# Reordering score, projection and softmax work within each trip of the attention loop

A Trainium2 kernel in raw Bass for eight cores, reviewed for correctness before it was run.

## The reference

~~~python
import numpy as np
import jax
import jax.numpy as jnp
def _softmax(x, axis=-1):
    return jax.nn.softmax(x, axis=axis)
def _gelu(x):
    return jax.nn.gelu(x, approximate=True)
def _silu(x):
    return jax.nn.silu(x)
def _sigmoid(x):
    return jax.nn.sigmoid(x)
def _layernorm(x, axis=-1, eps=1e-5):
    m = jnp.mean(x, axis=axis, keepdims=True)
    v = jnp.var(x, axis=axis, keepdims=True)
    return (x - m) / jnp.sqrt(v + eps)
def _scatter_add(tgt, idx, src, axis=0):
    return tgt.at[idx].add(src)
def _segment_sum(src, seg, n):
    return jax.ops.segment_sum(src, seg, n)
kernel_name = 'mk_recurrent_d1_jaxref_1024_42da5b'
def setup_inputs(seed: int = 0):
    np.random.seed(seed)
    _w = jnp.asarray
    def _L0_attn_setup():
        import jax, jax.numpy as jnp
        import numpy as np
        DIM_IN, DIM_OUT, DIM_INNER = (1024, 1024, 512)
        key = jax.random.key(seed)
        k1, k2, k3, k4 = jax.random.split(key, 4)
        x = jax.random.normal(k1, (4, 2048, DIM_IN), dtype=jnp.float32)
        w_qkv = jax.random.uniform(k2, (DIM_INNER * 3, DIM_IN), dtype=jnp.float32, minval=-1.0, maxval=1.0) / np.sqrt(DIM_IN)
        w_out = jax.random.uniform(k3, (DIM_OUT, DIM_INNER), dtype=jnp.float32, minval=-1.0, maxval=1.0) / np.sqrt(DIM_INNER)
        b_out = jax.random.uniform(k4, (DIM_OUT,), dtype=jnp.float32, minval=-1.0, maxval=1.0) / np.sqrt(DIM_INNER)
        return {'x': x, 'w_qkv': w_qkv, 'w_out': w_out, 'b_out': b_out}
    _L0_attn_in = _L0_attn_setup()
    def _L0_ffn_setup():
        import jax, jax.numpy as jnp
        import numpy as np
        DIM = 1024
        HIDDEN = 3072
        SCALE = 1.0 / 127.0
        def _dequant(w_int, dtype):
            return w_int.astype(dtype) * jnp.asarray(SCALE, dtype)
        key = jax.random.key(seed)
        k_x, k_g, k_u, k_d = jax.random.split(key, 4)
        x = jax.random.normal(k_x, (4, 2048, DIM), dtype=jnp.float32)
        w_gate = jax.random.randint(k_g, (HIDDEN, DIM), -127, 128, dtype=jnp.int32)
        w_up = jax.random.randint(k_u, (HIDDEN, DIM), -127, 128, dtype=jnp.int32)
        w_down = jax.random.randint(k_d, (DIM, HIDDEN), -127, 128, dtype=jnp.int32)
        return {'x': x, 'w_gate': w_gate, 'w_up': w_up, 'w_down': w_down}
    _L0_ffn_in = _L0_ffn_setup()
    _d = {
        "L0_attn_x": _L0_attn_in["x"],
        "L0_attn_w_qkv": _L0_attn_in["w_qkv"],
        "L0_attn_w_out": _L0_attn_in["w_out"],
        "L0_attn_b_out": _L0_attn_in["b_out"],
        "L0_ffn_w_gate": _L0_ffn_in["w_gate"],
        "L0_ffn_w_up": _L0_ffn_in["w_up"],
        "L0_ffn_w_down": _L0_ffn_in["w_down"],
    }
    _x0 = _d["L0_attn_x"]
    _d["L0_attn_x"] = jax.random.normal(jax.random.fold_in(jax.random.key(seed), 1), (8, 2048, 1024), dtype=_x0.dtype)
    del _x0
    return _d
def reference(L0_attn_x, L0_attn_w_qkv, L0_attn_w_out, L0_attn_b_out, L0_ffn_w_gate, L0_ffn_w_up, L0_ffn_w_down):
    def _L0_attn_ref(x, w_qkv, w_out, b_out):
        import jax, jax.numpy as jnp
        import numpy as np
        DIM_IN, DIM_OUT, DIM_INNER = (1024, 1024, 512)
        scale = DIM_INNER ** (-0.5)
        qkv = jnp.einsum('bnd,ed->bne', x, w_qkv)
        q, k, v = jnp.split(qkv, 3, axis=-1)
        sim = jnp.einsum('bid,bjd->bij', q, k) * scale
        n = sim.shape[-1]
        causal = jnp.tril(jnp.ones((n, n), dtype=bool))
        sim = jnp.where(causal[None], sim, -jnp.finfo(sim.dtype).max)
        attn = jax.nn.softmax(sim, axis=-1)
        out = jnp.einsum('bij,bjd->bid', attn, v)
        return jnp.einsum('bnd,od->bno', out, w_out) + b_out
    def _L0_ffn_ref(x, w_gate, w_up, w_down):
        import jax, jax.numpy as jnp
        import numpy as np
        DIM = 1024
        HIDDEN = 3072
        SCALE = 1.0 / 127.0
        def _dequant(w_int, dtype):
            return w_int.astype(dtype) * jnp.asarray(SCALE, dtype)
        wg = _dequant(w_gate, x.dtype)
        wu = _dequant(w_up, x.dtype)
        wd = _dequant(w_down, x.dtype)
        gate = jnp.einsum('bsd,hd->bsh', x, wg)
        up = jnp.einsum('bsd,hd->bsh', x, wu)
        h = jax.nn.silu(gate) * up
        return jnp.einsum('bsh,dh->bsd', h, wd)
    x = L0_attn_x
    xn = _layernorm(x, axis=-1)
    s = _L0_attn_ref(xn, L0_attn_w_qkv, L0_attn_w_out, L0_attn_b_out)
    g = _silu(_L0_ffn_ref(xn, L0_ffn_w_gate, L0_ffn_w_up, L0_ffn_w_down))
    x = x + s * g
    return x
~~~

## The kernel before

This version passed the check below.

Parts that the change does not touch are left out, as marked.

~~~python
import math
import contextlib
import numpy as np
import concourse.bass as bass
import concourse.mybir as mybir
import concourse.bass_utils as _bu
from concourse.bass_utils import run_bass_kernel_spmd
F32 = mybir.dt.float32
FP16 = mybir.dt.float16
I32 = mybir.dt.int32
AF = mybir.ActivationFunctionType
ALU = mybir.AluOpType
AX = mybir.AxisListType
T = 2048
D = 1024
DQ = 512
HID = 3072
NT = T // 128
KD = D // 128
KQ = DQ // 128
EPS = 1e-5
C_ATT = 1.0 / math.sqrt(DQ)
C127 = 1.0 / 127.0
C127SQ = 1.0 / (127.0 * 127.0)
NEG = -1.0e30
SA = 64.0
SP = 16.0
SG = 1.0 / 16.0
SD = 64.0
SH = 1.0 / 512.0
ENGINES = ("sy", "gp", "te", "ve", "se")
A11, A12, A22, S1, S2, S3, S4 = range(7)
LEFT = {1: A11, 2: A12, 3: S4, 4: A22, 5: S1, 6: S2, 7: S3}
B11, B12, B21, B22 = range(4)
T1, T2, T3, N4 = range(4)
RIGHT = {1: ("b", B11), 2: ("b", B21), 3: ("b", B22), 4: ("t", N4),
         5: ("t", T1), 6: ("t", T2), 7: ("t", T3)}
NTB = 4
NCELL = 6
CELL_STEPS = [("g", 1), ("g", 6), ("g", 5), ("u", 1), ("u", 6), ("u", 5), ("g", 2),
              ("g", 3), ("g", 7), ("u", 2), ("u", 3), ("u", 7), ("g", 4), ("u", 4)]
DOWN_STEPS = [1, 6, 5, 7, 3, 4, 2]
NSLOT = NCELL * len(CELL_STEPS) + NCELL * len(DOWN_STEPS)
NGRP = NSLOT // 2
RING = 11
# ... lines 46 to 74 left out
def build_program():
    nc = bass.Bass("TRN2", target_bir_lowering=False)
    x_d = nc.dram_tensor("x", [T, D], F32, kind="ExternalInput")
    wqkvT_d = nc.dram_tensor("wqkvT", [D, 3 * DQ], F32, kind="ExternalInput")
    woutT_d = nc.dram_tensor("woutT", [DQ, D], F32, kind="ExternalInput")
    brow_d = nc.dram_tensor("brow", [1, D], F32, kind="ExternalInput")
    wprep_d = nc.dram_tensor("wprep", [3 * NCELL, 128, 4, 1024], I32, kind="ExternalInput")
    ident_d = nc.dram_tensor("ident", [128, 128], F32, kind="ExternalInput")
    mask_d = nc.dram_tensor("mask", [128, 128], F32, kind="ExternalInput")
    out_d = nc.dram_tensor("out", [T, D], F32, kind="ExternalOutput")
    sscr_d = nc.dram_tensor("sscr", [T, D], F32)
    xs_d = nc.dram_tensor("xs_scr", [8, 128, 2, 7, 4, 128], FP16)
    wst_d = nc.dram_tensor("wst_scr", [128, NSLOT, 1024], FP16)
# ... lines 88 to 163 left out
    ps = nc.alloc_psum_tensor("ps", [128, 4096], F32).ap()
# ... lines 165 to 201 left out
    NP = NT // 2
# ... lines 203 to 341 left out
    def v_part(tc, b, quarters):
        k.wait("te", xn_ok[tc], *bank_free.get(b, ()))
        for q in quarters:
            k.wait("te", wv_hi[q])
            for hl, w in ((0, wvh), (1, wvh), (0, wvl)):
                if w is wvl:
                    k.wait("te", wv_ok[q])
                for kc in (2 * q, 2 * q + 1):
                    fin = kc == KD - 1 and w is wvl
                    t = mm(bank(b), xnT[hl][:, tc, kc], w[:, kc], kc == 0 and hl == 0 and w is wvh, fin, inc=fin)
        return t
    def evac_hi(b, t, dst, before=()):
# ... lines 354 to 437 left out
    NUNIT = 3 * NCELL
    NEARLY = 7
# ... lines 440 to 476 left out
        if u + 2 < (NEARLY if early else NUNIT):
            prep_load(u + 2)
    se_exp = [None] * NT
    pe_sc = [None] * NT
    ve_mask = [None] * NT
    ptr_done = [None] * NT
    inv_ok = [None] * NT
    oa_ok = [None] * NT
    kq_ok = [None] * 4
    wo_lo = [None] * KQ
    sc_free = {}
    tr_free = {}
    av_free = None
    out_free = None
    stl_sent = [None, None]
    def sc_base(i):
        return 1024 if i < 8 and i % 2 else 0
    def scores(i):
        qi = slice(i * 128, (i + 1) * 128)
        ncols = (i + 1) * 128
        for b in range((ncols + 511) // 512):
            nb = min(512, ncols - b * 512)
            kj = slice(b * 512, b * 512 + nb)
            lo = sc_base(i) + b * 512
            k.wait("te", kq_ok[i // 4], *sc_free[lo // 512])
            terms = []
            for kc in range(KQ):
                terms += three([qT[0][:, kc, qi], qT[1][:, kc, qi]], [kT[0][:, kc, kj], kT[1][:, kc, kj]])
            pe_sc[i] = mm_group(ps[:, lo:lo + nb], terms)
    def sc_mask(i):
        lo = sc_base(i) + i * 128
        dg = ps[:, lo:lo + 128]
        k.wait("ve", pe_sc[i])
        ve_mask[i] = tt(dg, dg, maskt, ALU.add)
    def softmax(i):
        row = ps[:, sc_base(i):sc_base(i) + (i + 1) * 128]
        k.wait("ve", ve_mask[i])
        if i:
            k.wait("ve", se_exp[i - 1])
        t = k.op("ve", lambda e: e.reduce_max(negmax, row, axis=AX.X, negate=True))
        k.wait("ve", t)
        t = k.op("ve", lambda e: e.tensor_scalar_mul(negcm, negmax, C_ATT / (SA * SA)))
        k.wait("se", t)
        if i:
            k.wait("se", ptr_done[i - 1])
        else:
            k.wait("se", *early_sent)
        if i >= 2:
            k.wait("se", inv_ok[i - 2])
        se_exp[i] = k.op("se", lambda e: e.activation(pfull[:, 0:(i + 1) * 128], row, AF.Exp, bias=negcm,
                                                      scale=C_ATT / (SA * SA), accum_out=rsum[i % 2]))
        for b in range((i + 4) // 4):
            sc_free[sc_base(i) // 512 + b] = (se_exp[i],)
    prep_load(0)
    prep_load(1)
    k.wait("te", t_ones, t_rows, *ps_free[1])
    for n in range(2):
        t_b = mm(psB[:, n * 512:(n + 1) * 512], ones1, brow[:, n * 512:(n + 1) * 512], True, True, inc=(n == 1))
    k.wait("se", t_b)
    se_bbc = copy("se", b_bc, psB)
    bank_free[4] = bank_free[5] = (se_bbc,)
    bank_free[6] = bank_free[7] = ps_free[0]
    all_ok = (xn_ok[NP - 1], xn_ok[NT - 1])
    room_ok = (s4_ok[NP - 1], slo[NP - 1], spill[NP - 2], spill[NP - 1])
    wo_r = woutT_d.ap().rearrange("(c p) o -> p c o", p=128)
    def wo_split(hw):
        k.wait("se", t_wo, wsplit[6], wsplit[7], wuse[6], wuse[7] if hw == 3 else None)
        t = copy("se", wo[0][hw], wof[hw], scale=SD)
        k.wait("ve", t)
        wo_lo[hw] = stt(wo[1][hw], wof[hw], SD, wo[0][hw], ALU.mult, ALU.subtract)
    grp = 0
    for mi in range(8):
        if 1 <= mi < 7:
            w_split(mi + 1)
        for n in range(4):
            b = grp % 8
            k.wait("te", wsplit[mi], *all_ok, *bank_free.get(b, ()))
            terms = []
            for kc in range(KD):
                terms += three([wqh[:, mi % 2, kc], wql[:, mi % 2, kc]],
                               [xnT[0][:, 4 * n:4 * n + 4, kc], xnT[1][:, 4 * n:4 * n + 4, kc]])
            t = mm_group(bank(b), terms)
            cols = slice(n * 512, (n + 1) * 512)
            dst = [x[:, mi % 4, cols] for x in (qT if mi < 4 else kT)]
            room = room_ok if mi >= 2 else ()
            t = evac_hi(b, t, dst, room)
            k.wait("ve", *room)
            t = evac_lo(b, t, dst)
            if mi == 7:
                kq_ok[n] = t
                if n == 0:
                    early_sent = (st_tok[NEARLY - 1], st_tok[NEARLY - 2])
                    sc_free.update({x: bank_free[x] for x in range(4)})
                    wo_split(0)
                elif n == 1:
                    scores(0)
                    sc_mask(0)
                    softmax(0)
                    wo_split(1)
                elif n == 2:
                    scores(1)
                    sc_mask(1)
                    wo_split(2)
            if grp in early_at:
                prep_unit(early_at[grp])
            grp += 1
        wuse[mi] = k.tok("pe")
        if mi + 2 < 8:
            wq_load(mi + 2)
        if mi == 6:
            k.wait("sy", st_tok[NEARLY - 1], st_tok[NEARLY - 2], ve_unit[NEARLY - 1])
            for hw in range(KQ):
                t_wo = k.dma("sy", wof[hw], wo_r[:, hw], "dWo")
    pe_qkv = k.tok("pe")
    tr_free.update({4: bank_free[4], 5: bank_free[5]})
    av_free = bank_free[6]
    out_free = bank_free[7]
    wo_split(3)
    k.wait("gp", k.tok("dZ0"), k.tok("dZ1"), pe_qkv)
    prep_load(NEARLY)
    prep_load(NEARLY + 1)
    ring_tok = [None] * (NTB * NGRP)
    ring_use = [None] * (NTB * NGRP)
    RING_A = 8
    def ring_load(n):
        if n >= NTB * NGRP:
            return
        gi = n % NGRP
        if n >= RING:
            k.wait("sy", ring_use[n - RING])
        elif n >= RING_A:
            k.wait("sy", k.tok("pe"), *stl_sent)
        if n < RING:
            k.wait("sy", st_tok[NUNIT - 1], st_tok[NUNIT - 2])
        ring_tok[n] = k.dma("sy", ring[n % RING], wst_d.ap()[:, 2 * gi:2 * gi + 2], f"rg{n % RING}")
    def turn(i, g, ready):
        b = 4 + g % 2
        k.wait("te", se_exp[i], *tr_free[b])
        jmax = min(4, i + 1 - g * 4)
        for j4 in range(jmax):
            j = g * 4 + j4
            o = bank(b)[:, j4 * 128:(j4 + 1) * 128]
            i_ = pfull[:, j * 128:(j + 1) * 128]
            t = k.op("te", lambda e, o=o, i_=i_: e.transpose(o, i_, ident), inc=(j4 == jmax - 1))
        ptr_done[i] = t
        src = bank(b).rearrange("p (c n) -> p c n", c=4)[:, 0:jmax]
        gs = slice(g * 4, g * 4 + jmax)
        k.wait("se", t)
        if i == 0:
            k.wait("se", wo_lo[1])
        t2 = copy("se", pT[0][:, gs], src, scale=SP)
        k.wait("ve", t2)
        done = stt(pT[1][:, gs], src, SP, pT[0][:, gs], ALU.mult, ALU.subtract)
        tr_free[b] = (done,)
        ready.append(done)
    def values(i, ready):
        nonlocal av_free
        k.wait("te", *av_free)
        for j in range(i + 1):
            if j % 4 == 0:
                k.wait("te", ready[j // 4])
            for m in range(KQ):
                o = bank(6)[:, m * 128:(m + 1) * 128]
                ds = slice(m * 128, (m + 1) * 128)
                for q, (va, pa) in enumerate(three([vtk[0][:, j, ds], vtk[1][:, j, ds]],
                                                   [pT[0][:, j], pT[1][:, j]])):
                    fin = j == i and q == 2
                    t = mm(o, va, pa, j == 0 and m == 0 and q == 0, fin, inc=fin and m == KQ - 1, shared=True)
        hi, lo = oaT[i % 2]
        hi, lo = (x.rearrange("p c n -> p (c n)") for x in (hi, lo))
        k.wait("se", t, wo_lo[KQ - 1])
        t = copy("se", hi, bank(6), scale=SG)
        k.wait("ve", t)
        oa_ok[i] = stt(lo, bank(6), SG, hi, ALU.mult, ALU.subtract)
        av_free = (oa_ok[i],)
    def project(i, n2):
        nonlocal out_free
        cols = slice(n2 * 512, (n2 + 1) * 512)
        oa = oaT[i % 2]
        k.wait("te", oa_ok[i], *out_free)
        terms = []
        for kc in range(KQ):
            terms += three([oa[0][:, kc], oa[1][:, kc]], [wo[0][kc][:, cols], wo[1][kc][:, cols]])
        t = mm_group(bank(7), terms)
        k.wait("ve", t, inv_ok[i], stl_sent[i % 2], wo_lo[KQ - 1])
        t = stt(stl[i % 2][:, cols], bank(7), invr[i % 2], b_bc[:, cols], ALU.mult, ALU.add)
        out_free = (t,)
        if n2 == 1:
            k.wait("sy", t)
            stl_sent[i % 2] = k.dma("sy", sscr_d.ap()[i * 128:(i + 1) * 128], stl[i % 2], f"dS{i % 2}")
    unit_at = {2, 4, 6, 7, 8, 9, 10, 11, 12, 13, 14}
    unit = NEARLY
    for i in range(NT):
        if 8 <= i + 1 < NT:
            scores(i + 1)
            sc_mask(i + 1)
        ready = []
        ngr = (i + 4) // 4
        for g in range(min(2, ngr)):
            turn(i, g, ready)
        if i + 2 < 8:
            scores(i + 2)
            sc_mask(i + 2)
        if i:
            project(i - 1, 0)
        for g in range(2, ngr):
            turn(i, g, ready)
        iv, rs = invr[i % 2], rsum[i % 2]
        k.wait("ve", se_exp[i])
        t = k.op("ve", lambda e, iv=iv, rs=rs: e.reciprocal(iv, rs))
        k.wait("ve", t)
        inv_ok[i] = k.op("ve", lambda e, iv=iv: e.tensor_scalar_mul(iv, iv, 1.0 / (SA * SP * SG * SD)))
        if i + 1 < NT:
            softmax(i + 1)
        values(i, ready)
        if i:
            project(i - 1, 1)
        if i in unit_at:
            prep_unit(unit)
            unit += 1
        if i == 12:
            for pr in range(2):
                xs_tok = k.dma("gp", xs[:, pr], xs_d.ap()[pr], "dXS")
        if i == NT - 2:
            assert unit == NUNIT
            for n in range(RING_A):
                ring_load(n)
    project(NT - 1, 0)
    project(NT - 1, 1)
    for n in range(RING_A, RING):
        ring_load(n)
    free = {0: sc_free[0][0], 1: sc_free[1][0], 2: sc_free[2][0], 3: sc_free[3][0], 4: tr_free[4][0],
            5: tr_free[5][0], 6: av_free[0], 7: out_free[0]}
    se_att = k.tok("se")
    ve_att = k.tok("ve")
    pe_att = k.tok("pe")
    k.wait("se", pe_att, ve_att)
    k.wait("ve", pe_att, se_att)
    GB = {"g": (0, 1, 2), "u": (3, 4, 5)}
    DB = {1: (6, 7), 2: (6, 7), 6: (1, 4), 7: (1, 4), 4: (1, 4), 5: (2, 5), 3: (2, 5)}
    slot_no = [0]
    d_busy = {}
    h_ready = {}
    pe_down = None
    se_u2g = None
    def product(tb, kind, pr):
        b = GB[kind][{1: 0, 2: 0, 6: 1, 7: 1, 4: 1, 5: 2, 3: 2}[pr]]
        n, s = divmod(slot_no[0], 2)
        slot_no[0] += 1
        k.wait("te", ring_tok[n], xs_tok, free[b])
        c = LEFT[pr]
        for hp in range(2):
            o = bank(b)[:, hp * 256:(hp + 1) * 256]
            for kc in range(4):
                w = ring[n % RING][:, s, hp * 512 + kc * 128: hp * 512 + (kc + 1) * 128]
                for hl in range(2):
                    fin = hp == 1 and kc == 3 and hl == 1
                    t = mm(o, w, xs[:, :, hl, c, kc], pr in (1, 6, 5) and hp == 0 and kc == 0 and hl == 0,
                           fin, inc=fin, shared=True)
        if s == 1:
            ring_use[n] = t
            ring_load(n + RING)
        return t
    def tail_ops(c, tk):
        t_s1 = [None]
        def s12():
            k.wait("ve", tk["h21"], *d_busy.get("f34", ()))
            t = tt(fh[:, S1], u_s1, fh[:, A22], ALU.add)
            k.wait("ve", t, tk["h11"])
            t_s1[0] = tt(fh[:, S2], fh[:, S1], fh[:, A11], ALU.subtract)
        def s34():
            k.wait("ve", *d_busy.get("f56", ()))
            tk["s3"] = tt(fh[:, S3], fh[:, A11], u_s1, ALU.subtract)
            k.wait("ve", t_s1[0], tk["h12"])
            tk["s4"] = tt(fh[:, S4], fh[:, A12], fh[:, S2], ALU.subtract)
        def dst(hl, lo, hi):
            return hA[hl][:, lo:hi, 2 * c:2 * c + 2].rearrange("p s a n -> p s (a n)")
        def hi_a():
            k.wait("se", pe_down, tk["h22"], tk["h11"], tk["h12"])
            tk["ha"] = copy("se", dst(0, 0, 3), fh[:, 0:3])
        def hi_s():
            k.wait("se", tk["s4"])
            tk["hs"] = copy("se", dst(0, 3, 7), fh[:, 3:7])
        def lo_a():
            k.wait("ve", tk["ha"])
            tk["la"] = h_ready[(c, "a")] = tt(dst(1, 0, 3), fh[:, 0:3], dst(0, 0, 3), ALU.subtract)
        def lo_s():
            k.wait("ve", tk["hs"])
            h_ready[(c, "s")] = tt(dst(1, 3, 7), fh[:, 3:7], dst(0, 3, 7), ALU.subtract)
        return {0: [s12], 1: [s34, hi_a], 2: [lo_a, hi_s], 3: [lo_s]}
    def silu(out, in_, scale):
        return k.op("se", lambda e: e.activation(out, in_, AF.Silu, scale=scale))
    def cell(tb, c, tail, prev):
        tk = {}
        for idx, (kind, pr) in enumerate(CELL_STEPS):
            t = product(tb, kind, pr)
            a, b, g = (bank(x) for x in GB[kind])
            if kind == "g":
                if pr == 1:
                    k.wait("se", t, prev.get("c21g"))
                    tk["s1g"] = copy("se", g_s1, a)
                    free[0] = tk["s1g"]
                elif pr == 6:
                    k.wait("ve", t, tk["s1g"], prev.get("h12"))
                    free[1] = tk["u2g"] = tt(g_u2, b, g_s1, ALU.add)
                elif pr == 5:
                    k.wait("ve", t, tk["s1g"], prev.get("h22"))
                    free[2] = tk["s15g"] = tt(g_s15, g, g_s1, ALU.add)
                elif pr == 2:
                    k.wait("se", t, prev.get("h21"))
                    free[0] = tk["sg11"] = silu(g_c11, a, C127)
                elif pr == 3:
                    k.wait("ve", t, tk["u2g"])
                    free[2] = x = tt(g_u2, g, g_u2, ALU.add)
                    k.wait("se", x)
                    tk["sg12"] = silu(g_u2, g_u2, C127)
                elif pr == 7:
                    k.wait("ve", t, tk["s15g"])
                    free[1] = x = tt(g_s15, b, g_s15, ALU.add)
                    k.wait("se", x)
                    tk["sg22"] = silu(g_s15, g_s15, C127)
                else:
                    k.wait("ve", t, tk["h11"])
                    free[1] = tk["c21g"] = tt(g_c11, b, g_s1, ALU.add)
                    k.wait("se", tk["c21g"])
                    tk["sg21"] = silu(g_c11, g_c11, C127)
            else:
                if pr == 1:
                    k.wait("se", t, prev.get("s3"))
                    free[3] = tk["s1u"] = copy("se", u_s1, a)
                elif pr == 6:
                    k.wait("ve", t, tk["s1u"])
                    free[4] = tk["u2u"] = tt(u_u2, b, u_s1, ALU.add)
                elif pr == 5:
                    k.wait("ve", t, tk["s1u"])
                    free[5] = tk["s15u"] = tt(u_s15, g, u_s1, ALU.add)
                elif pr == 2:
                    k.wait("ve", t, tk["sg11"], prev.get("ha"), prev.get("la"))
                    free[3] = tk["h11"] = stt(fh[:, A11], a, SH, g_c11, ALU.mult, ALU.mult)
                elif pr == 3:
                    k.wait("ve", t, tk["u2u"])
                    free[5] = x = tt(fh[:, A12], g, u_u2, ALU.add)
                    k.wait("ve", x, tk["sg12"])
                    tk["h12"] = stt(fh[:, A12], fh[:, A12], SH, g_u2, ALU.mult, ALU.mult)
                elif pr == 7:
                    k.wait("ve", t, tk["s15u"])
                    free[4] = x = tt(fh[:, A22], b, u_s15, ALU.add)
                    k.wait("ve", x, tk["sg22"])
                    tk["h22"] = stt(fh[:, A22], fh[:, A22], SH, g_s15, ALU.mult, ALU.mult)
                else:
                    k.wait("ve", t)
                    free[4] = x = tt(u_s1, b, u_s1, ALU.add)
                    k.wait("ve", x, tk["sg21"])
                    tk["h21"] = stt(u_s1, u_s1, SH, g_c11, ALU.mult, ALU.mult)
            for fn in tail.get(idx, ()):
                fn()
        return tk
    x_q = x_d.ap().rearrange("(i p) (b n) -> i b p n", p=128, b=2)
    s_q = sscr_d.ap().rearrange("(i p) (b n) -> i b p n", p=128, b=2)
    o_q = out_d.ap().rearrange("(i p) (b n) -> i b p n", p=128, b=2)
    blk_no = [0]
    sx_tok = {}
    sx_use = {}
    o_tok = {}
    all_blk = []
    for tb in range(NTB):
        for (ha, hb) in ((1, 1), (0, 1), (1, 0), (0, 0)):
            for j in range(2):
                all_blk.append((2 * tb + j + 8 * ha, hb))
    def sx_load(n):
        if n >= len(all_blk):
            return
        ti, hb = all_blk[n]
        if n >= 2:
            k.wait("gp", sx_use[n - 2])
        k.wait("gp", *s_all)
        k.dma("gp", sx[n % 2][:, 0], s_q[ti, hb], f"dL{n % 2}")
        sx_tok[n] = k.dma("gp", sx[n % 2][:, 1], x_q[ti, hb], f"dL{n % 2}")
    s_all = (k.tok("dS0"), k.tok("dS1"))
    sx_load(0)
    sx_load(1)
    def finish_block(buf, t_g):
        n = blk_no[0]
        blk_no[0] += 1
        ti, hb = all_blk[n]
        k.wait("ve", t_g, sx_tok[n])
        t = tt(buf, buf, sx[n % 2][:, 0], ALU.mult)
        k.wait("ve", t)
        sx_use[n] = t = tt(buf, buf, sx[n % 2][:, 1], ALU.add)
        eng = "sy" if n >= len(all_blk) - 2 else "gp"
        k.wait(eng, t)
        o_tok[n] = k.dma(eng, o_q[ti, hb], buf, f"dE{n % 2}" if eng == "sy" else f"dO{n % 8}")
        sx_load(n + 2)
        return o_tok[n]
    SC = C127SQ / SH
    def down(tb, tail):
        nonlocal pe_down
        tk = {}
        for idx, pr in enumerate(DOWN_STEPS):
            banks = DB[pr]
            fresh = pr in (1, 6, 5)
            c = LEFT[pr]
            split = tb == NTB - 1 and idx == len(DOWN_STEPS) - 1
            ts = [None, None]
            first_slot = slot_no[0]
            slot_no[0] += NCELL
            for js in ((0,), (1,)) if split else ((0, 1),):
                for u in range(NCELL):
                    n, s = divmod(first_slot + u, 2)
                    k.wait("te", ring_tok[n], *(free[banks[j]] for j in js), h_ready[(u, "a" if c < 3 else "s")])
                    for hp in range(2):
                        w = ring[n % RING][:, s, hp * 512:(hp + 1) * 512]
                        for j in js:
                            for hl in range(2):
                                first = fresh and u == 0 and hp == 0 and hl == 0
                                fin = u == NCELL - 1 and hp == 1 and hl == 1
                                last = hl == 1 and hp == 1
                                ts[j] = mm(bank(banks[j]), hA[hl][:, c, 2 * u + hp, j * 128:(j + 1) * 128], w,
                                           first, fin, inc=last, shared=True)
                    if s == 1 and js[-1] == 1:
                        ring_use[n] = ts[1]
                        ring_load(n + RING)
                    if idx == 0 and u in tail:
                        for fn in tail[u]:
                            fn()
# ... lines 902 to 952 left out
    with contextlib.ExitStack() as stack:
        sem_objs = {s: stack.enter_context(nc.semaphore(s)) for s in k.cnt}
# ... lines 955 to 972 left out
_PROG_CACHE = {}
# ... lines 974 to 1007 left out
~~~

## The change

The edit changes the order in which one attention trip queues its work. For the short rows (`i < 8`), softmax of row `i + 1` is queued right after the transposes and the reciprocal of row `i`. The scores of row `i + 2` and the first half of row `i - 1`'s projection follow it, so TensorE has work while ScalarE computes the next exponential. For rows with more than two transpose groups, the projection half still sits just before group 2, where it separates reuses of the two transpose banks.

~~~diff
--- before.py
+++ after.py
@@ -673,22 +673,24 @@
         ready = []
         ngr = (i + 4) // 4
         for g in range(min(2, ngr)):
             turn(i, g, ready)
-        if i + 2 < 8:
-            scores(i + 2)
-            sc_mask(i + 2)
-        if i:
-            project(i - 1, 0)
         for g in range(2, ngr):
+            if g == 2:
+                project(i - 1, 0)
             turn(i, g, ready)
         iv, rs = invr[i % 2], rsum[i % 2]
         k.wait("ve", se_exp[i])
         t = k.op("ve", lambda e, iv=iv, rs=rs: e.reciprocal(iv, rs))
         k.wait("ve", t)
         inv_ok[i] = k.op("ve", lambda e, iv=iv: e.tensor_scalar_mul(iv, iv, 1.0 / (SA * SP * SG * SD)))
         if i + 1 < NT:
             softmax(i + 1)
+        if i + 2 < 8:
+            scores(i + 2)
+            sc_mask(i + 2)
+        if i and ngr <= 2:
+            project(i - 1, 0)
         values(i, ready)
         if i:
             project(i - 1, 1)
         if i in unit_at:
~~~

## The check

The check is the build for the chip, then a run in the instruction-level simulator with its race detector on. The run must end, and the outputs must be finite and agree with the reference within bounds. The ways it can end:

A. it passes
B. a data race: two accesses to the same memory (SBUF, PSUM or DRAM) that nothing orders, a PSUM bank conflict among them
C. a semaphore race: a wait that different increments can meet, or an increment or clear that is not ordered with a wait and can change what the wait sees
D. deadlock or hang: instructions wait on each other for ever, whether the build finds the cycle, the simulator stops, or the run times out
E. NaN or inf turns up in an output or on the way
F. wrong values: finite, but they differ from the reference by more than the check allows
G. a read of memory that was never written or still holds another tile's data, or an access out of bounds
H. the build refuses the kernel: no space, an operand or instruction that the hardware rules do not allow, or a check of the builder such as low-precision accumulation
I. the chip stops the program with an error

## The review, before the run

**Scope.** For `i >= 8`, `ngr >= 3` and `i + 2 < 8` is false. `project(i - 1, 0)` then still falls between groups 1 and 2, so the emitted order is unchanged. Only trips 0 to 7 differ.

**Score banks: safe.** `sc_base` puts even rows in banks 0–1 and odd rows in banks 2–3 while `i < 8`.
- `scores(i + 2)` reuses row `i`'s banks and waits on `*sc_free[lo // 512]`, which is `se_exp[i]`.
- `softmax(i + 1)` now runs first, but it rewrites only the other parity's entries, since `i + 1 <= 6` here.
- Row 4 first touches bank 1 and row 5 bank 3. Both still hold the tokens copied from `bank_free`.
- `scores(8)` in trip 7 uses banks 0–2 and finds `se_exp[6]` and `se_exp[7]`.

**Mask before softmax: safe.** `softmax(i + 1)` needs `ve_mask[i + 1]`. That was emitted in trip `i - 1`, in the QKV phase for row 1, or at the top of trip 7 for row 8. No token is read before it is set.

**Deadlock: none found.** Every moved wait names an operation emitted earlier, so no cycle can form. Engine counts still follow emission order.

**pfull, rsum, negmax, negcm: safe.** The exponential waits on `ptr_done[i - 1]` and `inv_ok[i - 2]`. The maximum waits on `se_exp[i - 1]`, which also covers the earlier read of `negmax`.

**pT, oaT, banks 4–7, stl: safe.**
- Transposes follow the previous `values` in TensorE order, and the evacuations wait on them.
- Banks 4–5 use `tr_free`, bank 6 uses `av_free`, and bank 7 uses `out_free`.
- `oaT[(i - 1) % 2]` is not rewritten until `values(i + 1)`.
- Each `stl` half waits on `stl_sent[i % 2]`.

**invr: the doubtful place.** Two buffers alternate. `project(i - 2, 1)`, at the end of trip `i - 1`, reads `invr[i % 2]` as a scalar operand on VectorE. Trip `i` then overwrites that buffer with `e.reciprocal(iv, rs)`. The only wait directly before that write is `k.wait("ve", se_exp[i])`. That exponential was queued in trip `i - 1` before the projection, so it does not cover the read.

In the old order, `project(i - 1, 0)` stood between them. Its matmul waits on `*out_free`, the token of `project(i - 2, 1)`, and VectorE waits on that matmul. That chain ordered the read before the write. For `ngr <= 2` the chain now comes after the reciprocal.

Trip 2 in numbers:
- VectorE queues `project(0, 1)`, which reads `invr[0]`, then the `stt` of `turn(2, 0)`, then `reciprocal(2)`, which writes `invr[0]`.
- The turn waits on a ScalarE copy, which waits on TensorE transposes. Those wait on `se_exp[2]` and `tr_free[4]`, and both tokens are older than the projection.
- `prep_unit` does not intervene, because 1 is not in `unit_at`. Trips 4 and 6 have the same gap.
- `k.wait("ve", t)` after the reciprocal would cover the projection, but it comes after the write.

Only VectorE's queue order remains. The kernel elsewhere waits on VectorE's own reads before overwriting: `k.wait("ve", t, tk["h11"])` before `g_c11` is rewritten, and `prev.get("h12")` before `g_u2`. That suggests same-engine write-after-read needs a semaphore here. The Trainium skill's VectorE page shows that issue order does not make same-engine read-after-write safe, but it gives no such measurement for write-after-read. In-order execution would very likely still give the right numbers, so the risk is a race report rather than bad output. If the detector accepts same-engine order for write-after-read, this version passes.

**Numerics, shapes, operands:** unchanged. No new instruction, allocation or semaphore appears.

**Least trust:** the reciprocal's write into `invr[i % 2]` on trips 2, 4 and 6.

A 43%, B 50%, C 1%, D 2%, E 0.5%, F 1.5%, G 1%, H 0.5%, I 0.5%.

Forecast: B.

## The result

The version failed with a data race.

~~~text
RaceCondition: Single-core race (core 0)
WRITE(invr0_57) without proper synchronization with prior op READ(invr0_57) which is DVE instruction #236, but this WRITE is only synchronized with DVE instructions through #234.
Prior Instruction I-13021 : DVE TensorScalarPtr out=[dt.float32@stl0_100_set+512:[[1024, 128], [1, 512]]] in=[dt.float32@ps_set+3584:[[4096, 128], [1, 512]], dt.float32@invr0_57_set:[[1, 128], [1, 1]], dt.float32@b_bc_45_set+512:[[1024, 128], [1, 512]]] op0=AluOpType.mult reverse0=False op1=AluOpType.add reverse1=False apply_transpose=False is_tensor_scalar_addr=False is_scalar_tensor_tensor=True is_tensor_tensor_scan=False negate_second_output=False  update:S[ve]++1
Current Instruction I-13024 : DVE Reciprocal out=[dt.float32@invr0_57_set:[[1, 128], [1, 1]]] in=[dt.float32@rsum0_55_set:[[1, 128], [1, 1]]]  update:S[ve]++1
~~~

## The repair

A later version passed the same check. Against the failing version:

~~~diff
--- before.py
+++ after.py
@@ -483,18 +483,19 @@
     inv_ok = [None] * NT
     oa_ok = [None] * NT
     kq_ok = [None] * 4
     wo_lo = [None] * KQ
     sc_free = {}
     tr_free = {}
     av_free = None
     out_free = None
     stl_sent = [None, None]
+    pj_ok = [None] * NT
     def sc_base(i):
         return 1024 if i < 8 and i % 2 else 0
     def scores(i):
         qi = slice(i * 128, (i + 1) * 128)
         ncols = (i + 1) * 128
         for b in range((ncols + 511) // 512):
             nb = min(512, ncols - b * 512)
             kj = slice(b * 512, b * 512 + nb)
             lo = sc_base(i) + b * 512
@@ -656,36 +657,37 @@
         k.wait("te", oa_ok[i], *out_free)
         terms = []
         for kc in range(KQ):
             terms += three([oa[0][:, kc], oa[1][:, kc]], [wo[0][kc][:, cols], wo[1][kc][:, cols]])
         t = mm_group(bank(7), terms)
         k.wait("ve", t, inv_ok[i], stl_sent[i % 2], wo_lo[KQ - 1])
         t = stt(stl[i % 2][:, cols], bank(7), invr[i % 2], b_bc[:, cols], ALU.mult, ALU.add)
         out_free = (t,)
         if n2 == 1:
+            pj_ok[i] = t
             k.wait("sy", t)
             stl_sent[i % 2] = k.dma("sy", sscr_d.ap()[i * 128:(i + 1) * 128], stl[i % 2], f"dS{i % 2}")
     unit_at = {2, 4, 6, 7, 8, 9, 10, 11, 12, 13, 14}
     unit = NEARLY
     for i in range(NT):
         if 8 <= i + 1 < NT:
             scores(i + 1)
             sc_mask(i + 1)
         ready = []
         ngr = (i + 4) // 4
         for g in range(min(2, ngr)):
             turn(i, g, ready)
         for g in range(2, ngr):
             if g == 2:
                 project(i - 1, 0)
             turn(i, g, ready)
         iv, rs = invr[i % 2], rsum[i % 2]
-        k.wait("ve", se_exp[i])
+        k.wait("ve", se_exp[i], pj_ok[i - 2] if i >= 2 else None)
         t = k.op("ve", lambda e, iv=iv, rs=rs: e.reciprocal(iv, rs))
         k.wait("ve", t)
         inv_ok[i] = k.op("ve", lambda e, iv=iv: e.tensor_scalar_mul(iv, iv, 1.0 / (SA * SP * SG * SD)))
         if i + 1 < NT:
             softmax(i + 1)
         if i + 2 < 8:
             scores(i + 2)
             sc_mask(i + 2)
         if i and ngr <= 2:
~~~

## Which parts matter

Each of these was run through the same check:

- only the part of the repair at lines 492 to 492 (from `def sc_base(i):`) of the failing version: failed with a data race, as before
- the repair without its part at lines 665 to 665 (from `k.wait("sy", t)`) of the failing version: failed with a data race, as before
- the repair without its part at lines 682 to 682 (from `k.wait("ve", se_exp[i])`) of the failing version: failed with a data race, as before

## Why

**The fault.** `invr` is two buffers used in alternation. `project(i - 2, 1)`, queued at the end of trip `i - 1`, reads one of them as a scalar operand: `t = stt(stl[i % 2][:, cols], bank(7), invr[i % 2], ...)`. Trip `i` then overwrites the same buffer with `e.reciprocal(iv, rs)`. Both run on VectorE, and after the change no semaphore wait puts the read before the write.

**What used to order them.** Nothing at the reciprocal did so: `k.wait("ve", se_exp[i])` was the only wait there. The cover came from `project(i - 1, 0)`, which stood earlier in the trip.
- Its matmuls wait on `*out_free`, the token of `project(i - 2, 1)`.
- VectorE then waits on those matmuls.
- The reciprocal, queued later on VectorE, inherited that order.

The change moves `project(i - 1, 0)` behind the reciprocal when `ngr <= 2`. For `i >= 8` it still comes before.

**The message.** The earlier instruction writes `stl0_100_set+512`, so it is the second column half (`n2 == 1`) of an even row. It reads bank 7 (`ps_set+3584`, and 7 × 512 = 3584) and `invr0_57`. The later one is the reciprocal into `invr0_57`. That places the write in trip 2, 4 or 6; trip 2 is the first, but the text does not name the trip.

The numbers fit the new order. At the end of trip 1, VectorE's last three operations are:
1. the `stt` of `project(0, 0)`;
2. the `stt` of `values(1)`;
3. the `stt` of `project(0, 1)`.

If the third is #236, the first is #234. The matmuls of `project(0, 1)` wait on `out_free`, which is the first one's token, so VectorE is known to be synchronized through #234. In trip 2 neither the turn nor `se_exp[2]` adds a newer VectorE token. The reciprocal therefore runs with #235 and #236 uncovered. Trips 4 and 6 give the same pattern.

**The repair.** It has three parts.
- `pj_ok = [None] * NT` holds the tokens.
- `pj_ok[i] = t` records the `stt` of the second half.
- `k.wait("ve", se_exp[i], pj_ok[i - 2] if i >= 2 else None)` makes VectorE wait for that token before the reciprocal.

The token counts the increment printed as `update:S[ve]++1` on the reading instruction. The wait therefore orders the read before the write. It is a cure, not a way to quiet the check.

The runs agree with this. The list alone fails as before. The repair without the recording line fails as before, which fits a list that stays `None` and a wait that adds nothing. The repair without the longer wait fails as before. Leaving out only the list was not run, but both other parts use the name. No line of the repair is unrelated. For `i >= 8` the added wait is redundant by the chain above.

**Not settled.** Trips 3, 5 and 7 have the same shape on `invr[1]`, but `prep_unit` runs before each of them and its body is not printed in full. It may or may not have covered them.

## On a chip

Harm on a chip is unlikely but not ruled out. At least one other VectorE operation, the `stt` of `turn`, which itself waits on a ScalarE copy, stands between the read and the overwrite. The Trainium skill's VectorE page measures staleness only for same-engine reads after writes, and reports that one intervening operation removed it; nothing shown measures a write after a read between two VectorE instructions.

## The review in hindsight

The review was right in both letter and place. The step that decided it was asking what ordered the `invr` read before the change. It found the indirect chain through `*out_free` in `project(i - 1, 0)` and saw that the chain now follows the reciprocal when `ngr <= 2`. It also ruled out the turn's waits as a substitute, since `se_exp[2]` and `tr_free[4]` are older than the projection.

The open question was whether the detector accepts VectorE's own order for a write after a read. The review inferred from the kernel's habits, such as `k.wait("ve", t, tk["h11"])` before `g_c11` is rewritten, that it does not, but held this loosely: B 50% against A 43%. The run bears the inference out.

One gap remains: it named trips 2, 4 and 6 and said nothing about `invr[1]` in trips 3, 5 and 7. There the answer depends on `prep_unit`, which is not printed in full above.

## What to carry to other kernels

When a block is moved, list the waits it performs and ask which later writes relied on them, including buffers the block only reads. A two-buffer rotation whose last reader and next writer are compute instructions needs a wait, an explicit drain, or a chain of waits, that leads from the one to the other even when both run on VectorE: this check reported a VectorE write after a VectorE read that only queue order separated. Recording the last reader's token and waiting on it at the overwrite makes that order independent of the blocks queued between them, provided the token is recorded before the wait is queued; here a token that is still `None` adds no wait.
